# A change to a kernel

A Trainium2 kernel in raw Bass. Each change is traced through the code before it is run; then its result is given, and at the end why.

## The inputs

From the reference program:

~~~python
kernel_name = 'mk_seq_preln_d1_jaxref_r8_92c32f'
~~~

The reference program's inputs, by name, type and shape:

~~~text
L0_attn_x: float32 [16, 256, 128]
L0_attn_norm_w: float32 [128]
L0_attn_op_w: float32 [128, 128]
L0_attn_op_b: float32 [128]
L0_attn_f_in_w: float32 [514, 64]
L0_attn_f_conv_w: float32 [384, 4]
L0_attn_f_conv_b: float32 [384]
L0_attn_f_dt_bias: float32 [2]
L0_attn_f_A_log: float32 [2]
L0_attn_f_D: float32 [2]
L0_attn_f_gnorm_w: float32 [128]
L0_attn_f_outp_w: float32 [64, 128]
L0_attn_b_in_w: float32 [514, 64]
L0_attn_b_conv_w: float32 [384, 4]
L0_attn_b_conv_b: float32 [384]
L0_attn_b_dt_bias: float32 [2]
L0_attn_b_A_log: float32 [2]
L0_attn_b_D: float32 [2]
L0_attn_b_gnorm_w: float32 [128]
L0_attn_b_outp_w: float32 [64, 128]
L0_ffn_gate_w: float32 [64, 128]
L0_ffn_gate_bias: float32 [64]
L0_ffn_Wg: float32 [64, 88, 128]
L0_ffn_Wu: float32 [64, 88, 128]
L0_ffn_Wd: float32 [64, 128, 88]
L0_ffn_Sg: float32 [176, 128]
L0_ffn_Su: float32 [176, 128]
L0_ffn_Sd: float32 [128, 176]
~~~

## The kernel

This version passes the check below. Parts that the changes do not touch are left out, as marked.

~~~python
from contextlib import ExitStack
import concourse.bass as bass
from concourse import mybir
F32 = mybir.dt.float32
F32R = mybir.dt.float32r
ALU = mybir.AluOpType
ACT = mybir.ActivationFunctionType
X = mybir.AxisListType.X
P = 128
B, L, C = 16, 256, 128
T = B * L
HALF = C // 2
JT = L // P
NT = T // P
NHD = 2
HD = 64
LB = L + P
KCONV = 4
E, I, TOPK, NG, TOPG, SCALE = 64, 88, 8, 8, 4, 2.5
EPG = E // NG
SI = 2 * I
RC = E * I // P
SC = -(-SI // P)
NC = RC + SC
TB = 512
NB = T // TB
BT = TB // P
WCOLS = 3 * NC * P
WSTEP = WCOLS // (2 * B)
LAG = 3
HS = 256
EPS = 1e-5
TAPS = (((3, 2), (1, 0)), ((2, 3), (0, 1)))
LOWEST = -3.0e38
NCOL = 2 * (3 * KCONV + 3) + 7 + 4
CW, CB = (0, 15), (12, 27)
NWS = (30, 31)
NWN = 32
DCOL = (33, 34)
GN = (35, 36)
WDT = 37
ROW_DTB, ROW_ALOG, ROW_OPB, ROW_GB, NROW = 0, 4, 8, 8 + C, 8 + C + E
K_SCAN, K_TRI, NK = 0, LB, LB + NG * NG
def bidirectional_mamba_moe(nc, x_d, cols_d, rows_d, inw_d, mo_d, gwt_d, wall_d, const_d, out_d):
    decay_d = nc.dram_tensor("decay_scratch", (2 * NHD, T), F32, kind="Internal").ap()
    x2_d = nc.dram_tensor("x2_scratch", (T, C), F32, kind="Internal").ap()
    with ExitStack() as ctx:
        def sb(name, shape, dt=F32):
            return ctx.enter_context(nc.sbuf_tensor(name, shape, dt))
        def sem(name):
            return ctx.enter_context(nc.semaphore(name))
# ... lines 52 to 57 left out
        h_lo = [sb(f"h_lo{i}", [P, TB], F32R) for i in range(2)]
        gw_hi = sb("gw_hi", [P, E], F32R)
        gw_lo = sb("gw_lo", [P, E], F32R)
        scan_eye = sb("scan_eye", [P, LB])
        ident = scan_eye[:, 0:P]
        tri = sb("tri", [P, NG * NG])
        rows = sb("rows", [P, NROW])
        half_neg = sb("half_neg", [P, NT])
        eps_t = sb("eps_t", [P, BT])
        ones = sb("ones", [P, 1])
        ARENA = 11850
        arena = sb("arena", [P, ARENA])
        used = [0]
        def cut(*shape):
            n = 1
            for s in shape:
                n *= s
            at = used[0]
            used[0] += n
            assert used[0] <= ARENA, used[0]
            v = arena[:, at:at + n]
            if len(shape) == 2:
                return v.rearrange("p (a b) -> p a b", a=shape[0])
            if len(shape) == 3:
                return v.rearrange("p (a b c) -> p a b c", a=shape[0], b=shape[1])
            return v
        cols = cut(NCOL)
        wproj = cut(2, 7, P)
        mo_w = cut(2, P)
        dt_all = cut(NT, 2 * NHD)
        c1 = cut(NT)
        c2 = cut(NT)
        mean_rms = cut(NT, 2)
        xt = [cut(JT, C) for _ in range(2)]
        base = [cut(JT, C) for _ in range(2)]
        u2 = cut(JT, 2 * C)
        stack = [[cut(L + 4) for _ in range(2)] for _ in range(2)]
        szT1 = cut(L)
        shared = used[0]
        decay = [cut(NHD, LB) for _ in range(2)]
        ysqT = [cut(L) for _ in range(2)]
        lmask = [cut(NHD, LB) for _ in range(2)]
        szT = [cut(L), szT1]
        xT = [cut(L) for _ in range(2)]
        bT = [cut(L) for _ in range(2)]
        cT = [cut(L) for _ in range(2)]
        xdt = [cut(JT, NHD, HD) for _ in range(2)]
        yT = [cut(L) for _ in range(2)]
        rms = cut(2 * JT)
        used[0] = shared
        x_ring = cut(4 * BT, C)
        wnat = cut(2, 7, P)
        inw = cut(2, 4, HALF)
        xT_pro = cut(2, TB)
# ... lines 112 to 120 left out
        def x_block(n):
            if n in (4, 5):
                return w_stage[:, n - 4, 0:BT * C].rearrange("p (j c) -> p j c", j=BT)
            at = (n % 6) * BT
            return x_ring[:, at:at + BT, :]
# ... lines 126 to 151 left out
        bank = [ctx.enter_context(nc.psum_tensor(f"bank{i}", [P, 512], F32)) for i in range(8)]
# ... lines 153 to 156 left out
        init_done = sem("init_done")
# ... lines 158 to 169 left out
        mo_copied = sem("mo_copied")
# ... lines 171 to 186 left out
        u_ready = sem("u_ready")
        t_ready = sem("t_ready")
        stack_ready = sem("stack_ready")
        proj_ready = sem("proj_ready")
        silu_ready = sem("silu_ready")
        xtok_ready = sem("xtok_ready")
        g_ready = sem("g_ready")
        xdt_ready = sem("xdt_ready")
        l_ready = sem("l_ready")
        m_ready = sem("m_ready")
        y_ready = sem("y_ready")
        y1_ready = sem("y1_ready")
        y2_ready = sem("y2_ready")
        ysq_ready = sem("ysq_ready")
        ssq_ready = sem("ssq_ready")
        out_ready = sem("out_ready")
        msq_ready = sem("msq_ready")
        rms_ready = sem("rms_ready")
        base_half = sem("base_half")
        base_ready = sem("base_ready")
        x2_half = sem("x2_half")
        x2_ready = sem("x2_ready")
# ... lines 209 to 243 left out
        def sequences(eng, body):
            body(0, 0, 0)
            body(1, 0, 1)
            with eng.Fori(0, B // 2 - 2) as k:
                body(k * 2 + 2, k + 1, 0)
                body(k * 2 + 3, k + 1, 1)
            body(14, 7, 0)
            body(15, 7, 1)
        def blocks(eng, body):
            with eng.Fori(0, NB // 2 - 1) as k:
                body(k * 2, 0, True)
                body(k * 2 + 1, 1, True)
            body(NB - 2, 0, True)
            body(NB - 1, 1, False)
        def last(b, n):
            return isinstance(b, int) and b >= B - n
        def barrier(eng, s):
            eng.sem_inc(s, 1)
            eng.wait_ge(s, 5)
        def bc(ap, axis, n):
            v = ap.unsqueeze(axis)
            shape = list(v.shape)
            shape[axis] = n
            return v.to_broadcast(shape)
        @block.sync
        def _(sp):
            sp.dma_start(cols, cols_d).then_inc(inw_in, 16)
            sp.dma_start(inw, inw_d).then_inc(inw_in, 16)
            x_v = x_d.rearrange("(n p) c -> p n c", p=P)
            for n in range(NB):
# ... lines 274 to 276 left out
                if n == 0:
                    sp.dma_start(scan_eye[:, :], const_d[:, K_SCAN:K_SCAN + LB]).then_inc(eye_in, 16)
                if n == 5:
                    sp.dma_start(rows[:, :], rows_d.partition_broadcast(P).rearrange("p a c -> p (a c)")).then_inc(params_in, 16)
                    sp.dma_start(mo_sb[0:HALF, :, :], mo_d).then_inc(params_in, 16)
                    sp.dma_start(gwt, gwt_d).then_inc(params_in, 16)
# ... lines 283 to 285 left out
            def load_x(b, par):
                sp.dma_start(xt[par], x_seq[:, bass.ds(b, 1), :, :].rearrange("p o j c -> p (o j) c")).then_inc(x_in[par], 16)
            def load_decay(b, d):
                spans = (((1, 1, L - 1), (L + 1, P + 1, P - 1)), ((0, 0, P - 1), (P, 0, L - 1)))[d]
                for col, t, n in spans:
                    src = decay_d[NHD * d:NHD * d + NHD, bass.ds(b * L + t, n)].partition_broadcast(P)
                    sp.dma_start(decay[d][:, :, col:col + n], src).then_inc(decay_in[d], 16)
            def load_w(b, j):
                sp.dma_start(w_stage[:, j, :], wall_d[:, bass.ds(b * (2 * WSTEP) + j * WSTEP, WSTEP)]).then_inc(w_in[j], 16)
# ... lines 295 to 297 left out
            for r in range(2 * NHD):
                sp.dma_start(decay_d[r, :].rearrange("(n t) -> n t", t=P),
                             decT[r:P - (2 * NHD - 1) + r:2 * NHD, :]).then_inc(dec_out, 16)
            load_w(0, 0)
            load_w(0, 1)
            sp.wait_ge(dec_out, 16 * 2 * NHD)
            sp.wait_ge(pads_ready, 8)
            load_decay(0, 0)
            load_decay(0, 1)
            def body(b, half, par):
                if not (isinstance(b, int) and b == 0):
                    for j in range(2):
                        sp.wait_ge(wlo_ready, b * 2 + j - 1)
                        load_w(b, j)
                if not last(b, 2):
                    sp.wait_ge(base_half, b * 2 + 2)
                    sp.wait_ge(u_ready, b * 2 + 2)
                    load_x(b + 2, par)
                if not last(b, 1):
                    for d in range(2):
                        sp.wait_ge(l_ready, b * 2 + d + 1)
                        load_decay(b + 1, d)
                if not (isinstance(b, int) and b == 0):
                    store_x2(b - 1, 1 - par)
            def store_x2(b, par):
                sp.wait_ge(x2_ready, b * 2 + 2)
                sp.dma_start(x2_seq[:, bass.ds(b, 1), :, :].rearrange("p o j c -> p (o j) c"), base[par]).then_inc(x2_out[par], 16)
# ... lines 325 to 332 left out
            def load_x2(n):
                sp.dma_start(x2t, x2_blk[:, bass.ds(n, 1), :, :].rearrange("p o j c -> p (o j) c")).then_inc(x2_in, 16)
            load_x2(0)
            def out_body(n, par, more):
                if more:
                    sp.wait_ge(x2T_ready, n + 1)
                    sp.wait_ge(x3_ready, n * BT + BT)
                    load_x2(n + 1)
                sp.wait_ge(ob_ready, n + 3)
                sp.dma_start(out_blk[:, bass.ds(n, 1), :].rearrange("c o t -> c (o t)"), ob).then_inc(out_sent, 16)
            blocks(sp, out_body)
            sp.wait_ge(out_sent, 16 * NB + 16)
        @block.gpsimd
        def _(pool):
            pool.memset(wnat[:, 0, 6, :], 0.0).then_inc(init_done, 1)
            pool.memset(wnat[:, 1, 6, :], 0.0).then_inc(init_done, 1)
            pool.memset(half_neg[:, :], -0.5).then_inc(init_done, 1)
            pool.memset(ones[:, :], 1.0).then_inc(init_done, 1)
            pool.memset(eps_t[:, :], EPS).then_inc(init_done, 1)
            for par in range(2):
                pool.memset(stack[par][0][:, 0:3], 0.0).then_inc(pads_ready, 1)
                pool.memset(stack[par][1][:, L - 1:L + 2], 0.0).then_inc(pads_ready, 1)
            pool.wait_ge(init_done, 5)
            for n in range(NB):
                pool.wait_ge(mv_ready, n * BT + BT)
                tokens = x_block(n)
                pool.tensor_tensor(tokens, tokens, bc(mv[:, n * BT:n * BT + BT, 0], 2, C), ALU.subtract).then_inc(centered, 1)
            pool.wait_ge(dt_ready, NB)
            for d, (c0, c1_) in enumerate(((0, L), (P - 1, LB - 1))):
                pool.memset(decay[d][:, :, c0:c0 + 1], 0.0).then_inc(pads_ready, 1)
                pool.memset(decay[d][:, :, c1_:c1_ + 1], 0.0).then_inc(pads_ready, 1)
            def y2(b, d):
                pool.wait_ge(y1_ready, b * 2 + d + 1)
                pool.tensor_tensor(yT[d], yT[d], szT[d], ALU.mult).then_inc(y2_ready, 1)
            def rms_factor(b):
                pool.wait_ge(msq_ready, b + 1)
                pool.tensor_tensor(rms, rms, half_neg[:, 0:2 * JT], ALU.pow).then_inc(rms_ready, 1)
            def low_part(b, j):
                pool.wait_ge(whi_ready, b * 2 + j + 1)
                at = bass.ds(b * (2 * WSTEP) + j * WSTEP, WSTEP)
                pool.tensor_tensor(w_lo[:, at], w_stage[:, j, :], w_hi[:, at].bitcast(F32), ALU.subtract).then_inc(wlo_ready, 1)
            def body(b, half, par):
                start = isinstance(b, int) and b == 0
                if not start:
                    y2(b - 1, 1)
                pool.wait_ge(base_half, b * 2 + 2)
                pool.tensor_tensor(base[par], base[par], bc(rows[:, ROW_OPB:ROW_OPB + C], 1, JT), ALU.add).then_inc(base_ready, 1)
                low_part(b, 0)
                if not start:
                    rms_factor(b - 1)
                low_part(b, 1)
                y2(b, 0)
# ... lines 385 to 390 left out
            def rstd2(n):
                pool.wait_ge(mv2_ready, n * BT + BT)
                pool.tensor_tensor(rs2[:, 0, :], mv2[:, :, 1], eps_t[:, :], ALU.add).then_inc(rs2_half, 1)
                pool.wait_ge(rs2_half, n + 1)
                pool.tensor_tensor(rs2[:, 1, :], rs2[:, 0, :], half_neg[:, 0:BT], ALU.pow).then_inc(rs2_ready, 1)
            rstd2(0)
            def hidden(q, c):
                pool.wait_ge(a_ready, q + 1)
                pool.wait_ge(s_ready, q + 1)
                pool.wait_ge(lop_ready, q + 1)
                pool.tensor_tensor(h_t[c % 2][:, 0:HS], a_t[c % 2][:, 0:HS], s_t[c % 2][:, 0:HS], ALU.mult).then_inc(hp_ready, 1)
            hidden(0, 0)
            def blk(n, par, more):
                for c in range(NC):
                    q = n * NC + c
                    if more and c == 8:
                        rstd2(n + 1)
                    if more or c + 1 < NC:
                        hidden(q + 1, c + 1)
                    pool.wait_ge(hhi_ready, q + 1)
                    pool.tensor_tensor(h_lo[c % 2][:, 0:HS], h_t[c % 2][:, 0:HS], h_hi[c % 2][:, 0:HS].bitcast(F32), ALU.subtract).then_inc(lop_ready, 1)
            blocks(pool, blk)
        @block.scalar
        def _(act):
            act.wait_ge(inw_in, 32)
            act.wait_ge(init_done, 2)
            for g in range(3):
                for pair in range(2):
                    for s in range(2):
                        k = CW[1] + KCONV * g + TAPS[1][pair][s]
                        act.activation(wnat[:, 1, 2 * g + pair, HALF * s:HALF * s + HALF], inw[:, 1, 1 + g, :],
                                       ACT.Copy, scale=cols[:, k:k + 1])
            act.activation(wnat[:, 1, 6, HALF:P], inw[:, 1, 0, :], ACT.Copy).then_inc(wnat1_ready, 1)
            for i in range(4):
                act.wait_ge(wT_ready, i + 1)
# ... lines 426 to 431 left out
            for n in range(NB):
                act.wait_ge(xproT_ready, n + 1)
                if n >= 2:
                    act.wait_ge(dt_ready, n - 1)
                act.activation(xT_pro[:, n % 2, :], bank[4 + n % 2][:, :], ACT.Copy).then_inc(xproT_copied, 1)
                if n == NB - 2:
                    act.wait_ge(variance_ready, 1)
                    act.activation(root, variance, ACT.Sqrt).then_inc(root_ready, 1)
            act.wait_ge(params_in, 16 * 4)
            act.activation(ea, rows[:, ROW_ALOG:ROW_ALOG + 2 * NHD], ACT.Exp).then_inc(ea_ready, 1)
            act.activation(gw_hi[:, :], gwt, ACT.Copy).then_inc(gw_ready, 1)
            act.wait_ge(mo_ready, 1)
            for d in range(2):
                ins = act.activation(mo_w[:, d, :], bank[7][:, d * P:d * P + P], ACT.Copy,
                                     scale=cols[:, GN[d]:GN[d] + 1])
            ins.then_inc(mo_copied, 1)
            act.wait_ge(abs_ready, 1)
            act.activation(sp_e, sp_abs, ACT.Exp, scale=-1.0).then_inc(e_ready, 1)
            act.wait_ge(pads_ready, 4)
            def stacks(b, par):
                act.wait_ge(t_ready, b + 1)
                f, r = stack[par]
                T0, T1 = bank[4][:, 0:L], bank[4][:, L:2 * L]
                act.activation(f[0:HALF, 2:2 + L], T0[0:HALF, :], ACT.Copy).then_inc(stack_ready, 1)
                act.activation(f[HALF:P, 3:3 + L], T0[HALF:P, :], ACT.Copy).then_inc(stack_ready, 1)
                act.activation(r[HALF:P, 0:L], T1[HALF:P, :], ACT.Copy).then_inc(stack_ready, 1)
                act.activation(r[0:HALF, 0:L - 1], T1[0:HALF, 1:L], ACT.Copy).then_inc(stack_ready, 1)
            def silus(b, d):
                start = isinstance(b, int) and b == 0
                if not start:
                    act.wait_ge(y1_ready, b * 2 + d - 1)
                    act.wait_ge(xtok_ready, b * 2 + d - 1)
                    act.wait_ge(g_ready, b * 2 + d - 1)
                    act.wait_ge(y2_ready, b * 2 + d - 1)
                act.wait_ge(proj_ready, b * 4 + 2 * d + 1)
                bias = cols[:, CB[d]:CB[d] + 3]
                p0, p1 = bank[2 * d], bank[2 * d + 1]
                act.activation(xT[d], p0[:, 0:L], ACT.Silu, bias=bias[:, 0:1]).then_inc(silu_ready, 1)
                act.activation(bT[d], p0[:, L:2 * L], ACT.Silu, bias=bias[:, 1:2]).then_inc(silu_ready, 1)
                act.wait_ge(proj_ready, b * 4 + 2 * d + 2)
                act.activation(cT[d], p1[:, 0:L], ACT.Silu, bias=bias[:, 2:3]).then_inc(silu_ready, 1)
                act.activation(szT[d], p1[:, L:2 * L], ACT.Silu).then_inc(silu_ready, 1)
            def squares(b, d):
                act.wait_ge(y2_ready, b * 2 + d + 1)
                if not (isinstance(b, int) and b == 0):
                    act.wait_ge(ssq_ready, b)
                act.activation(ysqT[d], yT[d], ACT.Square).then_inc(ysq_ready, 1)
            def residual(b, half, par):
                if isinstance(b, int) and b == 0:
                    act.wait_ge(norm_ready, 1)
                act.wait_ge(x_in[par], half * 16 + 16)
                if not (isinstance(b, int) and b < 2):
                    act.wait_ge(x2_out[par], half * 16)
                for j in range(JT):
                    act.activation(base[par][:, j, :], xt[par][:, j, :], ACT.Identity, bias=c2[:, bass.ds(b * JT + j, 1)],
                                   scale=c1[:, bass.ds(b * JT + j, 1)]).then_inc(base_half, 1)
            def high_part(b, j):
                act.wait_ge(w_in[j], b * 16 + 16)
                act.activation(w_hi[:, bass.ds(b * (2 * WSTEP) + j * WSTEP, WSTEP)], w_stage[:, j, :], ACT.Copy).then_inc(whi_ready, 1)
            stacks(0, 0)
            act.wait_ge(arg_ready, 1)
            act.activation(sp_arg, sp_abs, ACT.Exp, scale=-1.0).then_inc(dec_ready, 1)
            act.wait_ge(decT_ready, 1)
            act.activation(decT, bank[7][:, L:L + P], ACT.Copy).then_inc(decT_copied, 1)
            def body(b, half, par):
                start = isinstance(b, int) and b == 0
                silus(b, 0)
                if not start:
                    squares(b - 1, 0)
                if not last(b, 1):
                    if not start:
                        act.wait_ge(proj_ready, b * 4)
                    stacks(b + 1, 1 - par)
                if not start:
                    squares(b - 1, 1)
                residual(b, half, par)
                high_part(b, 0)
                silus(b, 1)
                high_part(b, 1)
            sequences(act, body)
            squares(15, 0)
            squares(15, 1)
            act.wait_ge(ysq_ready, 2 * B)
            barrier(act, mamba_over)
            def x3_high(n, par):
                act.wait_ge(x3T_ready, n + 1)
                act.activation(x3_hi[par][:, :], bank[6][:, :], ACT.Copy).then_inc(x3hi_ready, 1)
            def x2_copy(n, par):
                act.wait_ge(x2T_ready, n + 1)
                act.wait_ge(ob_ready, n + 1)
                act.activation(x2T[par], bank[7][:, :], ACT.Copy).then_inc(x2T_copied, 1)
            def gate_exp(n):
                act.wait_ge(logits_ready, n + 1)
                act.activation(nexp, bank[6][:, 0:BT * E].rearrange("p (a b) -> p a b", a=BT), ACT.Exp, scale=-1.0).then_inc(nexp_ready, 1)
            def rw_copy(n, par):
                act.wait_ge(rwT_ready, n + 1)
                act.activation(rwb[par], bank[7][:, :], ACT.Copy).then_inc(rwb_ready, 1)
            def silu(q, c):
                act.wait_ge(gate_ready, q + 1)
                act.activation(s_t[c % 2], bank[c % 2][:, :], ACT.Silu).then_inc(s_ready, 1)
            x3_high(0, 0)
            x2_copy(0, 0)
# ... lines 534 to 536 left out
            def blk(n, par, more):
                for c in range(NC):
# ... lines 539 to 552 left out
                    act.wait_ge(down_done, q + 1)
                    act.activation(h_hi[c % 2][:, :], h_t[c % 2], ACT.Copy).then_inc(hhi_ready, 1)
            blocks(act, blk)
        @block.vector
        def _(dve):
            links = [0]
            def link(ins):
                links[0] += 1
                ins.then_inc(link_v, 1)
                dve.wait_ge(link_v, links[0])
            factors = mean_rms.rearrange("p n k -> p (n k)")
            def normed(b, half, par):
                dve.wait_ge(x_in[par], half * 16 + 16)
                for j in range(JT):
                    src = bc(xt[par][:, j, :].rearrange("p (d c) -> p d c", d=2), 2, 2)
                    i = b * JT + j
                    dve.tensor_scalar(u2[:, j, :].rearrange("p (d r c) -> p d r c", d=2, r=2), src,
                                      factors[:, bass.ds(i * 2, 1)], factors[:, bass.ds(i * 2 + 1, 1)],
                                      ALU.subtract, ALU.mult).then_inc(u_ready, 1)
            dve.wait_ge(inw_in, 32)
            dve.wait_ge(init_done, 1)
            for g in range(3):
                for pair in range(2):
# ... lines 576 to 579 left out
            dve.tensor_copy(wnat[:, 0, 6, 0:HALF], inw[:, 0, 0, :]).then_inc(wnat_ready, 1)
            dve.tensor_scalar(wdt, cols[:, WDT:WDT + 2 * NHD], cols[:, NWN:NWN + 1], None, ALU.mult).then_inc(wdt_ready, 1)
            for n in range(NB + 1):
                if n < NB:
# ... lines 584 to 592 left out
            link(dve.tensor_scalar(variance[:, 0, :], var, EPS, None, ALU.add))
            dve.scalar_tensor_tensor(variance[:, 1, :], variance[:, 0, :], EPS, var, ALU.mult, ALU.add).then_inc(variance_ready, 1)
            dve.wait_ge(root_ready, 1)
            link(dve.reciprocal(factor, root))
# ... lines 597 to 629 left out
            def scan(b, d):
                if not (isinstance(b, int) and b == 0):
                    dve.wait_ge(y_ready, b * 2 + d - 1)
                else:
                    dve.wait_ge(pads_ready, 8)
                dve.wait_ge(decay_in[d], b * 32 + 32)
                way = slice(None, None, 1 if d == 0 else -1)
                for h in range(NHD):
                    ins = dve.tensor_tensor_scan(lmask[d][:, h, way], decay[d][:, h, way], scan_eye[:, way],
                                                 0.0, ALU.mult, ALU.add)
                ins.then_inc(l_ready, 1)
            def xdt_step(b, d):
                dve.wait_ge(xtok_ready, b * 2 + d + 1)
                if not (isinstance(b, int) and b == 0):
                    dve.wait_ge(y_ready, b * 2 + d - 1)
                dtv = dt_all.rearrange("p (b j) h -> p b j h", j=JT)[:, bass.ds(b, 1), :, NHD * d:NHD * d + NHD]
                dtv = dtv.rearrange("p o j h -> p (o j) h")
                dve.tensor_tensor(xdt[d], bank[5][:, 0:L].rearrange("p (j h c) -> p j h c", j=JT, h=NHD),
                                  bc(dtv, 3, HD), ALU.mult).then_inc(xdt_ready, 1)
            def m_step(b, d):
                dve.wait_ge(g_ready, b * 2 + d + 1)
                dve.wait_ge(l_ready, b * 2 + d + 1)
                dve.tensor_tensor(lmask[d], bc(bank[6][:, 0:LB], 1, NHD), lmask[d], ALU.mult).then_inc(m_ready, 1)
            def y1(b, d):
                dve.wait_ge(y_ready, b * 2 + d + 1)
                dve.wait_ge(silu_ready, b * 8 + 4 * d + 1)
                if not (isinstance(b, int) and b == 0):
                    dve.wait_ge(out_ready, b)
                    dve.wait_ge(ysq_ready, b * 2)
                dve.scalar_tensor_tensor(yT[d], xT[d], cols[:, DCOL[d]:DCOL[d] + 1], bank[7][:, 0:L],
                                         ALU.mult, ALU.add).then_inc(y1_ready, 1)
            def mean_square(b):
                dve.wait_ge(ssq_ready, b + 1)
                dve.wait_ge(x2_ready, b * 2)
                dve.tensor_scalar(rms, bank[7][:, L:L + 2 * JT], 1.0 / C, EPS, ALU.mult, ALU.add).then_inc(msq_ready, 1)
            def x2_step(b, par):
                dve.wait_ge(out_ready, b + 1)
                dve.wait_ge(rms_ready, b + 1)
                dve.wait_ge(base_ready, b + 1)
                for d in range(2):
                    for j in range(JT):
                        m = d * JT + j
                        dve.scalar_tensor_tensor(base[par][:, j, :], bank[4][:, m * P:m * P + P], rms[:, m:m + 1],
                                                 base[par][:, j, :], ALU.mult, ALU.add)\
                           .then_inc(x2_half if d == 0 else x2_ready, 1)
                    if d == 0:
                        dve.wait_ge(x2_half, b * 2 + 2)
            dve.wait_ge(t_ready, 1)
            normed(1, 0, 1)
            def body(b, half, par):
                start = isinstance(b, int) and b == 0
                scan(b, 0)
                if not start:
                    y1(b - 1, 1)
                scan(b, 1)
                xdt_step(b, 0)
                m_step(b, 0)
                if not start:
                    mean_square(b - 1)
                xdt_step(b, 1)
                m_step(b, 1)
                if not start:
                    x2_step(b - 1, 1 - par)
                y1(b, 0)
                if not last(b, 2):
                    dve.wait_ge(t_ready, b + 2)
                    normed(b + 2, half + 1, par)
            sequences(dve, body)
            y1(15, 1)
            mean_square(15)
            x2_step(15, 1)
            dve.sem_inc(ob_ready, 2)
            dve.sem_inc(lov_ready, 2)
            dve.wait_ge(x2_ready, 2 * B)
            barrier(dve, mamba_over)
            ROUTE = 31
# ... lines 706 to 708 left out
                def rlink(k, ins):
                    ins.then_inc(route_link, 1)
                    dve.wait_ge(route_link, r + k)
# ... lines 712 to 770 left out
            def stats2(n, t0, t1):
                if t0 == 0:
                    dve.wait_ge(x2_in, n * 16 + 16)
                for t in range(t0, t1):
                    dve.bn_stats(st2[:, t, :], x2t[:, t, :]).then_inc(stat2_ready, 1)
            def aggr2(n):
                for t in range(BT):
                    dve.bn_aggr(mv2[:, t, :], st2[:, t, :]).then_inc(mv2_ready, 1)
            def x3_step(n, t0, t1):
                if t0 == 0:
                    dve.wait_ge(rs2_ready, n + 1)
                for t in range(t0, t1):
                    dve.tensor_scalar(x3t[:, t, :], x2t[:, t, :], mv2[:, t, 0:1], rs2[:, 1, t:t + 1],
                                      ALU.subtract, ALU.mult).then_inc(x3_ready, 1)
            def x3_low(n, par):
                dve.wait_ge(x3hi_ready, n + 1)
                dve.tensor_tensor(x3_lo[par][:, :], bank[6][:, :], x3_hi[par][:, :].bitcast(F32), ALU.subtract).then_inc(x3lo_ready, 1)
            def weigh(n, q, c, par):
                dve.wait_ge(up_ready, q + 1)
                if c % NC < RC:
                    if c % NC == 0:
                        dve.wait_ge(rwb_ready, n + 1)
                    dve.tensor_tensor(a_t[c % 2], bank[2 + c % 2][:, :], rwb[par], ALU.mult).then_inc(a_ready, 1)
                else:
                    dve.tensor_copy(a_t[c % 2], bank[2 + c % 2][:, :]).then_inc(a_ready, 1)
            def hidden(q, c):
                dve.wait_ge(a_ready, q + 1)
                dve.wait_ge(s_ready, q + 1)
                dve.wait_ge(lov_ready, q + 1)
                dve.tensor_tensor(h_t[c % 2][:, HS:TB], a_t[c % 2][:, HS:TB], s_t[c % 2][:, HS:TB], ALU.mult).then_inc(hv_ready, 1)
# ... lines 801 to 837 left out
            def blk(n, par, more):
                for c in range(LAG, NC + LAG if more else NC):
                    step(n, c, par, more)
                dve.wait_ge(down_done, n * NC + NC + 2)
                dve.wait_ge(x2T_copied, n + 1)
                dve.wait_ge(out_sent, n * 16 + 16)
                dve.tensor_tensor(ob, bank[4 + par][:, :], x2T[par], ALU.add).then_inc(ob_ready, 1)
            blocks(dve, blk)
        @block.tensor
        def _(pe):
# ... lines 848 to 875 left out
            def decays_turned():
                pe.wait_ge(dec_ready, 1)
                pe.transpose(bank[7][:, L:L + P], sp_arg, ident).then_inc(decT_ready, 1)
            def tokensT(b):
                pe.wait_ge(u_ready, b * 2 + 2)
                for d in range(2):
                    for j in range(JT):
                        ins = pe.transpose(bank[4][:, d * L + j * P:d * L + j * P + P],
                                           u2[:, j, d * C:d * C + C], ident)
                ins.then_inc(t_ready, 1)
            def proj(b, d, par):
                pe.wait_ge(stack_ready, b * 4 + 4)
                if not (isinstance(b, int) and b == 0):
                    pe.wait_ge(silu_ready, b * 8 + 4 * d - 4)
                elif d == 0:
                    pe.wait_ge(wT_copied, 4)
                s = stack[par][d]
                near, far = (s[:, 2:2 + L], s[:, 0:L]) if d == 0 else (s[:, 0:L], s[:, 2:2 + L])
                for half in range(2):
                    if half == 1 and d == 0 and isinstance(b, int) and b == 0:
                        decays_turned()
                    for g in range(2):
                        w = 2 * half + g
                        o = bank[2 * d + half][:, g * L:g * L + L]
                        if w < 3:
                            pe.matmul(o, wproj[:, d, 2 * w, :], near, start=True, stop=False)
                            ins = pe.matmul(o, wproj[:, d, 2 * w + 1, :], far, start=False, stop=True)
                        else:
                            ins = pe.matmul(o, wproj[:, d, 6, :], near, start=True, stop=True)
                    ins.then_inc(proj_ready, 1)
            def scores_of(b, d):
                pe.wait_ge(silu_ready, b * 8 + 4 * d + 3)
                if d or not (isinstance(b, int) and b == 0):
                    pe.wait_ge(m_ready, b * 2 + d)
                    pe.wait_ge(xdt_ready, b * 2 + d)
                G = bank[6]
                for j in range(JT):
                    ins = pe.transpose(bank[5][:, j * P:j * P + P], xT[d][:, j * P:j * P + P], ident)
                ins.then_inc(xtok_ready, 1)
                if d == 0:
                    pe.matmul(G[:, 0:L], bT[d][:, 0:P], cT[d][:, 0:L], start=True, stop=True)
                    ins = pe.matmul(G[:, L:LB], bT[d][:, P:L], cT[d][:, P:L], start=True, stop=True)
                else:
                    pe.matmul(G[:, 0:P], bT[d][:, 0:P], cT[d][:, 0:P], start=True, stop=True)
                    ins = pe.matmul(G[:, P:LB], bT[d][:, P:L], cT[d][:, 0:L], start=True, stop=True)
                ins.then_inc(g_ready, 1)
            def y_of(b, d):
                pe.wait_ge(m_ready, b * 2 + d + 1)
                pe.wait_ge(xdt_ready, b * 2 + d + 1)
                if d or not (isinstance(b, int) and b == 0):
                    pe.wait_ge(y1_ready, b * 2 + d)
                if not (isinstance(b, int) and b == 0):
                    pe.wait_ge(msq_ready, b)
                for h in range(NHD):
                    o = bank[7][HD * h:HD * h + HD, :]
                    m = lmask[d][:, h, :]
                    src, one, both = (0, 0, P) if d == 0 else (1, P, 0)
                    m0 = m[:, 0:L] if d == 0 else m[:, P:LB]
                    m1 = m[:, L:LB] if d == 0 else m[:, 0:P]
                    pe.matmul(o[:, one:one + P], xdt[d][:, src, h, :], m0[:, one:one + P], start=True, stop=True)
                    pe.matmul(o[:, both:both + P], xdt[d][:, src, h, :], m0[:, both:both + P], start=True, stop=False)
                    ins = pe.matmul(o[:, both:both + P], xdt[d][:, 1 - src, h, :], m1, start=False, stop=True)
                ins.then_inc(y_ready, 1)
            def out_of(b):
                pe.wait_ge(y2_ready, b * 2 + 2)
                pe.wait_ge(ysq_ready, b * 2 + 2)
                for d in range(2):
                    for j in range(JT):
                        m = d * JT + j
                        ins = pe.matmul(bank[7][:, L + m:L + m + 1], ysqT[d][:, j * P:j * P + P], ones[:, :], start=True, stop=True)
                ins.then_inc(ssq_ready, 1)
                if not (isinstance(b, int) and b == 0):
                    pe.wait_ge(x2_ready, b * 2)
                if not last(b, 2):
                    pe.wait_ge(stack_ready, b * 4 + 12)
                for d in range(2):
                    for j in range(JT):
                        m = d * JT + j
                        ins = pe.matmul(bank[4][:, m * P:m * P + P], yT[d][:, j * P:j * P + P], mo_w[:, d, :], start=True, stop=True)
                ins.then_inc(out_ready, 1)
            tokensT(0)
            def body(b, half, par):
                start = isinstance(b, int) and b == 0
                proj(b, 0, par)
                if not last(b, 1):
                    if not start:
                        pe.wait_ge(x2_ready, b * 2 - 2)
                    pe.wait_ge(stack_ready, b * 4 + 4)
                    tokensT(b + 1)
                if not start:
                    y_of(b - 1, 1)
                proj(b, 1, par)
                scores_of(b, 0)
                if not start:
                    out_of(b - 1)
                scores_of(b, 1)
                y_of(b, 0)
            sequences(pe, body)
            y_of(15, 1)
            out_of(15)
            pe.sem_inc(down_done, 2)
            pe.wait_ge(out_ready, B)
            barrier(pe, mamba_over)
            def w(kind, c):
                at = (kind * NC + c) * P
                return w_hi[:, at:at + P], w_lo[:, at:at + P]
            def three(o, wk, hi, lo, first, final):
                pe.matmul(o, wk[0], hi, start=first, stop=False)
                pe.matmul(o, wk[1], hi, start=False, stop=False)
                return pe.matmul(o, wk[0], lo, start=False, stop=final)
# ... lines 986 to 1009 left out
            def turn_rw(n):
                pe.wait_ge(rwp_ready, n + 1)
                pe.wait_ge(x2T_copied, n + 1)
                for t in range(BT):
                    ins = pe.transpose(bank[7][:, t * P:t * P + P], rwp[:, t, :], ident)
                ins.then_inc(rwT_ready, 1)
            def gate_up(c, odd, par):
                hi, lo = x3_hi[par][:, :], x3_lo[par][:, :]
                three(bank[2 + odd][:, :], w(1, c), hi, lo, True, True).then_inc(up_ready, 1)
                three(bank[odd][:, :], w(0, c), hi, lo, True, True).then_inc(gate_ready, 1)
            turn(0)
            logits(0, 0)
# ... lines 1022 to 1048 left out
def kernel(**inputs):
# ... lines 1050 to 1052 left out
    a = {k: np.asarray(v) for k, v in inputs.items()}
    def at(name):
        return a["L0_attn_" + name]
    f32 = np.float32
    cols = np.zeros((P, NCOL), f32)
    rows = np.zeros((1, NROW), f32)
    inw = np.zeros((P, 2, 4, HALF), f32)
    mo = np.zeros((HALF, 4, P), f32)
    for d, p in enumerate(("f_", "b_")):
        cols[:, CW[d]:CW[d] + 12] = at(p + "conv_w").reshape(3, P, KCONV).transpose(1, 0, 2).reshape(P, 12)
        cols[:, CB[d]:CB[d] + 3] = at(p + "conv_b").reshape(3, P).T
        own = slice(HALF * d, HALF * d + HALF)
        cols[:HALF, NWS[d]] = at("norm_w")[own]
        cols[HALF:, NWS[d]] = at("norm_w")[own]
        for h in range(NHD):
            cols[HD * h:HD * h + HD, DCOL[d]] = at(p + "D")[h]
        cols[:, GN[d]] = at(p + "gnorm_w")
        cols[own, WDT + NHD * d:WDT + NHD * d + NHD] = at(p + "in_w")[4 * P:, :].T
        inw[:, d] = at(p + "in_w")[:4 * P].reshape(4, P, HALF).transpose(1, 0, 2)
        rows[0, ROW_DTB + NHD * d:ROW_DTB + NHD * d + NHD] = at(p + "dt_bias")
        rows[0, ROW_ALOG + NHD * d:ROW_ALOG + NHD * d + NHD] = at(p + "A_log")
        mo[:, 2 * d] = at(p + "outp_w")
        mo[:, 2 * d + 1] = at("op_w").T[own]
    cols[:, NWN] = at("norm_w")
    rows[0, ROW_OPB:ROW_OPB + C] = at("op_b")
    rows[0, ROW_GB:ROW_GB + E] = a["L0_ffn_gate_bias"]
    wall = np.zeros((P, 3, NC * P), f32)
    for k, (routed, shared) in enumerate((("Wg", "Sg"), ("Wu", "Su"))):
# ... lines 1081 to 1097 left out
    args = [nc.dram_tensor("in_" + k, v.shape, mybir.dt.from_np(v.dtype), kind="ExternalInput").ap() for k, v in arrays.items()]
    args.append(nc.dram_tensor("out_0", (C, T), F32, kind="ExternalOutput").ap())
# ... lines 1100 to 1103 left out
~~~

## The check

Each version is built for the chip and then run in the instruction-level simulator with its race detector on. The run must end, and the outputs must be finite and agree with the reference within bounds. A version can fail by a data race, a semaphore race, a deadlock, NaN or inf, wrong values, a read of memory that it has not written, or a refusal by the build. The simulator fills memory that was never written with NaN and refuses most reads of bytes that still belong to an earlier tile. The race detector takes semaphore waits and drains, with what follows from them, as order. Queue order serves between TensorE's matmuls and transposes, except in the row-tile case below; on another engine it does not order a compute instruction's write after an earlier compute instruction's read, whatever the distance. It also counts as data races, when nothing orders them, two engines on one PSUM bank and 32-partition quadrant, reads included; two matmuls from different row tiles of one tiling mode into one bank and quadrant; and two Pool instructions in which different Q7 cores both read or both write the same 16 partitions, the cores being counted from each operand's start partition. A wait on an engine's compute instruction covers its earlier compute instructions. Most reads of SBUF or PSUM bytes last written under another tensor's name are refused, padding included.

## Change 1, to the kernel above

~~~diff
--- before.py
+++ after.py
@@ -32,14 +32,13 @@
 EPS = 1e-5
 TAPS = (((3, 2), (1, 0)), ((2, 3), (0, 1)))
 LOWEST = -3.0e38
-NCOL = 2 * (3 * KCONV + 3) + 7 + 4
+NCOL = 2 * (3 * KCONV + 3) + 5 + 4
 CW, CB = (0, 15), (12, 27)
 NWS = (30, 31)
 NWN = 32
-DCOL = (33, 34)
-GN = (35, 36)
-WDT = 37
-ROW_DTB, ROW_ALOG, ROW_OPB, ROW_GB, NROW = 0, 4, 8, 8 + C, 8 + C + E
+GN = (33, 34)
+WDT = 35
+ROW_DTB, ROW_ALOG, ROW_D, ROW_OPB, ROW_GB, NROW = 0, 4, 8, 12, 12 + C, 12 + C + E
 K_SCAN, K_TRI, NK = 0, LB, LB + NG * NG
 def bidirectional_mamba_moe(nc, x_d, cols_d, rows_d, inw_d, mo_d, gwt_d, wall_d, const_d, out_d):
     decay_d = nc.dram_tensor("decay_scratch", (2 * NHD, T), F32, kind="Internal").ap()
@@ -64,7 +63,6 @@
         rows = sb("rows", [P, NROW])
         half_neg = sb("half_neg", [P, NT])
         eps_t = sb("eps_t", [P, BT])
-        ones = sb("ones", [P, 1])
         ARENA = 11850
         arena = sb("arena", [P, ARENA])
         used = [0]
@@ -92,17 +90,19 @@
         base = [cut(JT, C) for _ in range(2)]
         u2 = cut(JT, 2 * C)
         stack = [[cut(L + 4) for _ in range(2)] for _ in range(2)]
-        szT1 = cut(L)
+        sz1 = cut(JT, C)
+        squared = cut(C)
+        sums = [cut(2 * JT) for _ in range(2)]
         shared = used[0]
         decay = [cut(NHD, LB) for _ in range(2)]
-        ysqT = [cut(L) for _ in range(2)]
+        yT = cut(2 * JT, P)
         lmask = [cut(NHD, LB) for _ in range(2)]
-        szT = [cut(L), szT1]
+        sz = [cut(JT, C), sz1]
         xT = [cut(L) for _ in range(2)]
         bT = [cut(L) for _ in range(2)]
         cT = [cut(L) for _ in range(2)]
         xdt = [cut(JT, NHD, HD) for _ in range(2)]
-        yT = [cut(L) for _ in range(2)]
+        y = [cut(JT, C) for _ in range(2)]
         rms = cut(2 * JT)
         used[0] = shared
         x_ring = cut(4 * BT, C)
@@ -197,8 +197,9 @@
         y_ready = sem("y_ready")
         y1_ready = sem("y1_ready")
         y2_ready = sem("y2_ready")
-        ysq_ready = sem("ysq_ready")
         ssq_ready = sem("ssq_ready")
+        yT_ready = sem("yT_ready")
+        yT_copied = sem("yT_copied")
         out_ready = sem("out_ready")
         msq_ready = sem("msq_ready")
         rms_ready = sem("rms_ready")
@@ -260,6 +261,8 @@
         def barrier(eng, s):
             eng.sem_inc(s, 1)
             eng.wait_ge(s, 5)
+        def heads(ap, h):
+            return ap.rearrange("p (j h c) -> p j h c", j=JT, h=NHD)[:, :, h, :]
         def bc(ap, axis, n):
             v = ap.unsqueeze(axis)
             shape = list(v.shape)
@@ -347,12 +350,11 @@
             pool.memset(wnat[:, 0, 6, :], 0.0).then_inc(init_done, 1)
             pool.memset(wnat[:, 1, 6, :], 0.0).then_inc(init_done, 1)
             pool.memset(half_neg[:, :], -0.5).then_inc(init_done, 1)
-            pool.memset(ones[:, :], 1.0).then_inc(init_done, 1)
             pool.memset(eps_t[:, :], EPS).then_inc(init_done, 1)
             for par in range(2):
                 pool.memset(stack[par][0][:, 0:3], 0.0).then_inc(pads_ready, 1)
                 pool.memset(stack[par][1][:, L - 1:L + 2], 0.0).then_inc(pads_ready, 1)
-            pool.wait_ge(init_done, 5)
+            pool.wait_ge(init_done, 4)
             for n in range(NB):
                 pool.wait_ge(mv_ready, n * BT + BT)
                 tokens = x_block(n)
@@ -363,7 +365,7 @@
                 pool.memset(decay[d][:, :, c1_:c1_ + 1], 0.0).then_inc(pads_ready, 1)
             def y2(b, d):
                 pool.wait_ge(y1_ready, b * 2 + d + 1)
-                pool.tensor_tensor(yT[d], yT[d], szT[d], ALU.mult).then_inc(y2_ready, 1)
+                pool.tensor_tensor(y[d], y[d], sz[d], ALU.mult).then_inc(y2_ready, 1)
             def rms_factor(b):
                 pool.wait_ge(msq_ready, b + 1)
                 pool.tensor_tensor(rms, rms, half_neg[:, 0:2 * JT], ALU.pow).then_inc(rms_ready, 1)
@@ -459,7 +461,6 @@
             def silus(b, d):
                 start = isinstance(b, int) and b == 0
                 if not start:
-                    act.wait_ge(y1_ready, b * 2 + d - 1)
                     act.wait_ge(xtok_ready, b * 2 + d - 1)
                     act.wait_ge(g_ready, b * 2 + d - 1)
                     act.wait_ge(y2_ready, b * 2 + d - 1)
@@ -470,12 +471,19 @@
                 act.activation(bT[d], p0[:, L:2 * L], ACT.Silu, bias=bias[:, 1:2]).then_inc(silu_ready, 1)
                 act.wait_ge(proj_ready, b * 4 + 2 * d + 2)
                 act.activation(cT[d], p1[:, 0:L], ACT.Silu, bias=bias[:, 2:3]).then_inc(silu_ready, 1)
-                act.activation(szT[d], p1[:, L:2 * L], ACT.Silu).then_inc(silu_ready, 1)
-            def squares(b, d):
+                act.activation(sz[d], p1[:, L:2 * L].rearrange("p (j c) -> p j c", j=JT), ACT.Silu).then_inc(silu_ready, 1)
+            def squares(b, d, par):
                 act.wait_ge(y2_ready, b * 2 + d + 1)
+                if not (isinstance(b, int) and b < 2):
+                    act.wait_ge(msq_ready, b - 1)
+                for j in range(JT):
+                    m = d * JT + j
+                    act.activation(squared, y[d][:, j, :], ACT.Square, accum_out=sums[par][:, m:m + 1]).then_inc(ssq_ready, 1)
+            def y_copy(b):
+                act.wait_ge(yT_ready, b + 1)
                 if not (isinstance(b, int) and b == 0):
-                    act.wait_ge(ssq_ready, b)
-                act.activation(ysqT[d], yT[d], ACT.Square).then_inc(ysq_ready, 1)
+                    act.wait_ge(out_ready, b)
+                act.activation(yT, bank[4][:, :].rearrange("p (m t) -> p m t", t=P), ACT.Copy).then_inc(yT_copied, 1)
             def residual(b, half, par):
                 if isinstance(b, int) and b == 0:
                     act.wait_ge(norm_ready, 1)
@@ -497,21 +505,24 @@
                 start = isinstance(b, int) and b == 0
                 silus(b, 0)
                 if not start:
-                    squares(b - 1, 0)
+                    squares(b - 1, 0, 1 - par)
                 if not last(b, 1):
                     if not start:
                         act.wait_ge(proj_ready, b * 4)
                     stacks(b + 1, 1 - par)
                 if not start:
-                    squares(b - 1, 1)
+                    squares(b - 1, 1, 1 - par)
                 residual(b, half, par)
                 high_part(b, 0)
                 silus(b, 1)
+                if not start:
+                    y_copy(b - 1)
                 high_part(b, 1)
             sequences(act, body)
-            squares(15, 0)
-            squares(15, 1)
-            act.wait_ge(ysq_ready, 2 * B)
+            squares(15, 0, 1)
+            squares(15, 1, 1)
+            y_copy(15)
+            act.wait_ge(yT_copied, B)
             barrier(act, mamba_over)
             def x3_high(n, par):
                 act.wait_ge(x3T_ready, n + 1)
@@ -644,7 +655,7 @@
                     dve.wait_ge(y_ready, b * 2 + d - 1)
                 dtv = dt_all.rearrange("p (b j) h -> p b j h", j=JT)[:, bass.ds(b, 1), :, NHD * d:NHD * d + NHD]
                 dtv = dtv.rearrange("p o j h -> p (o j) h")
-                dve.tensor_tensor(xdt[d], bank[5][:, 0:L].rearrange("p (j h c) -> p j h c", j=JT, h=NHD),
+                dve.tensor_tensor(xdt[d], bank[5][:, d * L:d * L + L].rearrange("p (j h c) -> p j h c", j=JT, h=NHD),
                                   bc(dtv, 3, HD), ALU.mult).then_inc(xdt_ready, 1)
             def m_step(b, d):
                 dve.wait_ge(g_ready, b * 2 + d + 1)
@@ -652,16 +663,18 @@
                 dve.tensor_tensor(lmask[d], bc(bank[6][:, 0:LB], 1, NHD), lmask[d], ALU.mult).then_inc(m_ready, 1)
             def y1(b, d):
                 dve.wait_ge(y_ready, b * 2 + d + 1)
-                dve.wait_ge(silu_ready, b * 8 + 4 * d + 1)
                 if not (isinstance(b, int) and b == 0):
-                    dve.wait_ge(out_ready, b)
-                    dve.wait_ge(ysq_ready, b * 2)
-                dve.scalar_tensor_tensor(yT[d], xT[d], cols[:, DCOL[d]:DCOL[d] + 1], bank[7][:, 0:L],
-                                         ALU.mult, ALU.add).then_inc(y1_ready, 1)
-            def mean_square(b):
-                dve.wait_ge(ssq_ready, b + 1)
+                    dve.wait_ge(yT_ready, b)
+                    dve.wait_ge(ssq_ready, b * 2 * JT)
+                for h in range(NHD):
+                    at = ROW_D + NHD * d + h
+                    ins = dve.scalar_tensor_tensor(heads(y[d].rearrange("p j c -> p (j c)"), h), heads(bank[5][:, d * L:d * L + L], h),
+                                                   rows[:, at:at + 1], heads(bank[7][:, d * L:d * L + L], h), ALU.mult, ALU.add)
+                ins.then_inc(y1_ready, 1)
+            def mean_square(b, par):
+                dve.wait_ge(ssq_ready, b * 2 * JT + 2 * JT)
                 dve.wait_ge(x2_ready, b * 2)
-                dve.tensor_scalar(rms, bank[7][:, L:L + 2 * JT], 1.0 / C, EPS, ALU.mult, ALU.add).then_inc(msq_ready, 1)
+                dve.tensor_scalar(rms, sums[par], 1.0 / C, EPS, ALU.mult, ALU.add).then_inc(msq_ready, 1)
             def x2_step(b, par):
                 dve.wait_ge(out_ready, b + 1)
                 dve.wait_ge(rms_ready, b + 1)
@@ -685,7 +698,7 @@
                 xdt_step(b, 0)
                 m_step(b, 0)
                 if not start:
-                    mean_square(b - 1)
+                    mean_square(b - 1, 1 - par)
                 xdt_step(b, 1)
                 m_step(b, 1)
                 if not start:
@@ -696,7 +709,7 @@
                     normed(b + 2, half + 1, par)
             sequences(dve, body)
             y1(15, 1)
-            mean_square(15)
+            mean_square(15, 1)
             x2_step(15, 1)
             dve.sem_inc(ob_ready, 2)
             dve.sem_inc(lov_ready, 2)
@@ -901,16 +914,19 @@
                             pe.matmul(o, wproj[:, d, 2 * w, :], near, start=True, stop=False)
                             ins = pe.matmul(o, wproj[:, d, 2 * w + 1, :], far, start=False, stop=True)
                         else:
-                            ins = pe.matmul(o, wproj[:, d, 6, :], near, start=True, stop=True)
+                            for j in range(JT):
+                                ins = pe.matmul(o[:, j * P:j * P + P], near[:, j * P:j * P + P], wproj[:, d, 6, :], start=True, stop=True)
                     ins.then_inc(proj_ready, 1)
             def scores_of(b, d):
                 pe.wait_ge(silu_ready, b * 8 + 4 * d + 3)
                 if d or not (isinstance(b, int) and b == 0):
                     pe.wait_ge(m_ready, b * 2 + d)
-                    pe.wait_ge(xdt_ready, b * 2 + d)
+                if not (isinstance(b, int) and b == 0):
+                    pe.wait_ge(y1_ready, b * 2 + d - 1)
                 G = bank[6]
                 for j in range(JT):
-                    ins = pe.transpose(bank[5][:, j * P:j * P + P], xT[d][:, j * P:j * P + P], ident)
+                    at = d * L + j * P
+                    ins = pe.transpose(bank[5][:, at:at + P], xT[d][:, j * P:j * P + P], ident)
                 ins.then_inc(xtok_ready, 1)
                 if d == 0:
                     pe.matmul(G[:, 0:L], bT[d][:, 0:P], cT[d][:, 0:L], start=True, stop=True)
@@ -922,28 +938,20 @@
             def y_of(b, d):
                 pe.wait_ge(m_ready, b * 2 + d + 1)
                 pe.wait_ge(xdt_ready, b * 2 + d + 1)
-                if d or not (isinstance(b, int) and b == 0):
-                    pe.wait_ge(y1_ready, b * 2 + d)
                 if not (isinstance(b, int) and b == 0):
-                    pe.wait_ge(msq_ready, b)
+                    pe.wait_ge(y1_ready, b * 2 + d - 1)
+                elif d == 0:
+                    pe.wait_ge(mo_copied, 1)
+                blocks_of = ((0, 0, 0), (1, 0, 1), (2, 1, 1)) if d == 0 else ((0, 0, 0), (1, 1, 0), (2, 1, 1))
                 for h in range(NHD):
-                    o = bank[7][HD * h:HD * h + HD, :]
-                    m = lmask[d][:, h, :]
-                    src, one, both = (0, 0, P) if d == 0 else (1, P, 0)
-                    m0 = m[:, 0:L] if d == 0 else m[:, P:LB]
-                    m1 = m[:, L:LB] if d == 0 else m[:, 0:P]
-                    pe.matmul(o[:, one:one + P], xdt[d][:, src, h, :], m0[:, one:one + P], start=True, stop=True)
-                    pe.matmul(o[:, both:both + P], xdt[d][:, src, h, :], m0[:, both:both + P], start=True, stop=False)
-                    ins = pe.matmul(o[:, both:both + P], xdt[d][:, 1 - src, h, :], m1, start=False, stop=True)
+                    for place, src, to in blocks_of:
+                        at = d * L + to * P + h * HD
+                        alone = to == d
+                        ins = pe.matmul(bank[7][:, at:at + HD], lmask[d][:, h, place * P:place * P + P], xdt[d][:, src, h, :],
+                                        start=alone or place == d, stop=alone or place == d + 1)
                 ins.then_inc(y_ready, 1)
-            def out_of(b):
+            def turn_y(b):
                 pe.wait_ge(y2_ready, b * 2 + 2)
-                pe.wait_ge(ysq_ready, b * 2 + 2)
-                for d in range(2):
-                    for j in range(JT):
-                        m = d * JT + j
-                        ins = pe.matmul(bank[7][:, L + m:L + m + 1], ysqT[d][:, j * P:j * P + P], ones[:, :], start=True, stop=True)
-                ins.then_inc(ssq_ready, 1)
                 if not (isinstance(b, int) and b == 0):
                     pe.wait_ge(x2_ready, b * 2)
                 if not last(b, 2):
@@ -951,7 +959,14 @@
                 for d in range(2):
                     for j in range(JT):
                         m = d * JT + j
-                        ins = pe.matmul(bank[4][:, m * P:m * P + P], yT[d][:, j * P:j * P + P], mo_w[:, d, :], start=True, stop=True)
+                        ins = pe.transpose(bank[4][:, m * P:m * P + P], y[d][:, j, :], ident)
+                ins.then_inc(yT_ready, 1)
+            def out_of(b):
+                pe.wait_ge(yT_copied, b + 1)
+                for d in range(2):
+                    for j in range(JT):
+                        m = d * JT + j
+                        ins = pe.matmul(bank[4][:, m * P:m * P + P], yT[:, m, :], mo_w[:, d, :], start=True, stop=True)
                 ins.then_inc(out_ready, 1)
             tokensT(0)
             def body(b, half, par):
@@ -967,11 +982,14 @@
                 proj(b, 1, par)
                 scores_of(b, 0)
                 if not start:
+                    turn_y(b - 1)
+                scores_of(b, 1)
+                if not start:
                     out_of(b - 1)
-                scores_of(b, 1)
                 y_of(b, 0)
             sequences(pe, body)
             y_of(15, 1)
+            turn_y(15)
             out_of(15)
             pe.sem_inc(down_done, 2)
             pe.wait_ge(out_ready, B)
@@ -1064,13 +1082,12 @@
         own = slice(HALF * d, HALF * d + HALF)
         cols[:HALF, NWS[d]] = at("norm_w")[own]
         cols[HALF:, NWS[d]] = at("norm_w")[own]
-        for h in range(NHD):
-            cols[HD * h:HD * h + HD, DCOL[d]] = at(p + "D")[h]
         cols[:, GN[d]] = at(p + "gnorm_w")
         cols[own, WDT + NHD * d:WDT + NHD * d + NHD] = at(p + "in_w")[4 * P:, :].T
         inw[:, d] = at(p + "in_w")[:4 * P].reshape(4, P, HALF).transpose(1, 0, 2)
         rows[0, ROW_DTB + NHD * d:ROW_DTB + NHD * d + NHD] = at(p + "dt_bias")
         rows[0, ROW_ALOG + NHD * d:ROW_ALOG + NHD * d + NHD] = at(p + "A_log")
+        rows[0, ROW_D + NHD * d:ROW_D + NHD * d + NHD] = at(p + "D")
         mo[:, 2 * d] = at(p + "outp_w")
         mo[:, 2 * d + 1] = at("op_w").T[own]
     cols[:, NWN] = at("norm_w")
~~~

### Trace

1. Diff, in order.
- Columns: `NCOL` goes 41 to 39, `DCOL` goes, `GN`=(33,34), `WDT`=35. `ROW_D`=8, `ROW_OPB`=12, `NROW`=12+C+E.
- SBUF: `ones` goes. `sz1`, `squared`, `sums` are cut before `shared`; `yT`, `sz`, `y` replace `ysqT`, `szT`, the old `yT`.
- Semaphores: `ysq_ready` goes; `yT_ready`, `yT_copied` arrive. Helper `heads`.
- Pool: one memset fewer, `init_done` 4; `y2` works on `y`, `sz`.
- ACT: `silus` loses a y1 wait; `squares` accumulates into `sums`; `y_copy` reads bank 4.
- DVE: `xdt_step` reads bank 5 at `d*L`; `y1` reads banks 5 and 7; `mean_square` reads `sums`.
- PE: z is projected token-major; `scores_of` writes bank 5 at `d*L`; `y_of` writes bank 7 at `d*L`; `turn_y` is new; `out_of` uses `yT`.
- Host: D moves to `rows`.

2. Constants. 30+5+4=39, and WDT spans 35..38, which fits. `rows[0, 8+2d:10+2d]` takes two values of D, ending at 12=`ROW_OPB`. DVE's first read of `rows` in `y1(0,0)` follows `y_ready`, which follows `silu_ready`, which ACT issues after `act.wait_ge(params_in, 16 * 4)`. Closed.

3. Space. Permanent cuts: 39+1792+256+128+32+32+64+512+512+512+1040+256+128+8=5311 words, against 5177 before. The overlay of the sequence phase is 6404 words, ending at 11715 of 11850. The prologue cuts at lines 112 to 120 are left out, so their total cannot be formed. Within the overlay every offset is unchanged.

4. `init_done`. Pool itself makes the four increments and waits for 4; ACT waits 2, DVE 1 in printed lines. These close.

5. Z projection. `near[:, j*P:j*P+P]` is lhsT and `wproj[:, d, 6, :]` rhs, so the output is [token, channel] at columns L+j·128. `sz[d]` reads it as (j c). Layouts agree.

6. `y_of` values. Old d=0: src 0 mask columns 0:P to token block 0, P:2P to block 1; src 1 mask 2P:3P to block 1. The table (0,0,0),(1,0,1),(2,1,1) agrees. Old d=1: src 1 P:2P to 0, 2P:3P to 1, src 0 0:P to 0; its table agrees too. What about the flags?
- d=0: place 0 is alone, start true. Place 1: `place == d` is false, start false. Its columns' written bits were cleared by place 0's start over the whole bank, so it overwrites. Place 2 adds. By the written bits alone, the values come out right.
- d=1: place 0 (to 0): alone false, 0==1 false, start false. Place 1 (to 0): 1==1, start true. It overwrites the columns that place 0 has just filled.
So in the backward direction the src 0 to token block 0 term is lost. The Trainium skill's PSUM page says the first matmul flag overwrites its outputs. That is a value fault in every sequence.

7. `y1` operands. in0 is `heads(bank[5]...)`, in1 is `heads(bank[7]...)`: two PSUM tensor inputs to one VectorE instruction. The Trainium skill's PSUM page allows at most one, and says the second reads as zeros with no error reported. The scan term or its equivalent would be lost on the chip. Whether the build refuses it is not stated.

8. Bank 5 ordering. It now has readers at two times: `xdt_step(b,d)` and later `y1(b,d)`. Does `scores_of(b,1)` meet `xdt_step(b,0)`? It waits `m_ready` 2b+1, and `m_step(b,0)` follows `xdt_step(b,0)` on DVE, so the wait covers the read. Closed.

9. Does `scores_of(b,0)` meet `y1(b-1,1)`? Take b=1. PE order: `proj(1,0)`, `tokensT(2)`, `y_of(0,1)`, `proj(1,1)`, `scores_of(1,0)`. The last transposes into `bank[5][:, 0:256]`. Its waits:
- `silu_ready` 8+3=11, from `silus(1,0)`, which itself waits `xtok_ready`, `g_ready`, `y2_ready` at 1.
- `m_ready` 2, from `m_step(0,1)`, before `y1(0,1)` on DVE.
- `pe.wait_ge(y1_ready, b * 2 + d - 1)` = 1, that is `y1(0,0)`.
`y1(0,1)` is the second increment, and reads `bank[5][:, 256:512]` over all partitions after `y_ready` 2.
Earlier PE waits: `tokensT(2)` takes `u_ready` 6, from `normed(2)` in DVE body 0; `proj(1,1)` takes `silu_ready` 8. Neither reaches DVE body 1's `y1(0,1)`. Columns are disjoint, but bank and quadrants are one.

10. Middle trip b=7: the waits are y1 13, m 14, silu 59, while the reader is y1 number 14. Last, b=15: y1 29 against reader number 30. `turn_y(14)`, whose `y2_ready` 30 would cover it, is issued only after `scores_of(15,0)`. The pair stays unordered each time.

11. Bank 7. `y_of(b,1)` against `y1(b,0)`: it waits `y1_ready` 2b, short of 2b+1. For b up to 13, `tokensT(b+2)` waits `u_ready` 2b+6, given by `normed(b+2)` after `y1(b,0)`, which covers it. For b=14, body 15 has no `tokensT`; m_ready 30 and y1_ready 28 leave `y1(14,0)` (number 29) unordered. `y_of(15,1)` waits 30 while `y1(15,0)` is number 31: open too.

12. Old prologue contents of bank 7: ACT's mo and decT copies precede `silus(0,0)`, and PE's `silu_ready` 3 covers both. Closed.

13. `turn_y`, `y_copy`, `out_of` at b=1: transposes wait y2 4, x2 2, stack 16; ACT copies at `yT_ready` 2 with `out_ready` 1; `out_of(1)` waits `yT_copied` 2. ACT's `silus(2,1)` precedes `y_copy(1)`, and PE's `scores_of(2,1)` needs that, `m_ready` 5 and `y1_ready` 4. No cycle. `x2_step(1)` comes after `m_step(2,1)` and needs `out_ready` 2, which PE reaches. `sums[par]` reuse waits `msq_ready` b-1. Closed.

14. Weighing. The bank 5 pair first arises in body 1 on every schedule, as an ordering gap the race detector counts. The lost accumulation of step 6 is certain. A build refusal of the two PSUM inputs remains possible, without a stated rule that the builder checks it. The forecast is a data race on bank 5 between PE's `scores_of(1,0)` and DVE's `y1(0,1)`.

Verdict before the run: it fails with a data race (chance of passing: 3 in 100).

### Result

The version was refused by the build.

~~~text
AssertionError: scalar_tensor_tensor: in0 and in1 cannot both be in PSUM; an instruction reads at most one non-scalar input from PSUM (copy one to SBUF first)
  line 710, in _: sequences(dve, body)
  line 246, in sequences: body(0, 0, 0)
  line 706, in body: y1(b, 0)
  line 671, in y1: ins = dve.scalar_tensor_tensor(heads(y[d].rearrange("p j c -> p (j c)"), h), heads(bank[5][:, d * L:d * L + L], h),
~~~

## Trying a fix

Step 7 already found the fault the message names: in `y1(0, 0)`, in0 is the `heads(bank[5]...)` view and in1 the `heads(bank[7]...)` view, both in PSUM. The repair must leave one PSUM input per instruction. Steps 6, 9, 10 and 11 name the flag and bank ordering slips that the same patch mends.

~~~diff
--- before.py
+++ after.py
@@ -662,6 +662,5 @@
                 dve.wait_ge(l_ready, b * 2 + d + 1)
                 dve.tensor_tensor(lmask[d], bc(bank[6][:, 0:LB], 1, NHD), lmask[d], ALU.mult).then_inc(m_ready, 1)
-            def y1(b, d):
-                dve.wait_ge(y_ready, b * 2 + d + 1)
+            def skip_part(b, d):
                 if not (isinstance(b, int) and b == 0):
                     dve.wait_ge(yT_ready, b)
@@ -669,7 +668,10 @@
                 for h in range(NHD):
                     at = ROW_D + NHD * d + h
-                    ins = dve.scalar_tensor_tensor(heads(y[d].rearrange("p j c -> p (j c)"), h), heads(bank[5][:, d * L:d * L + L], h),
-                                                   rows[:, at:at + 1], heads(bank[7][:, d * L:d * L + L], h), ALU.mult, ALU.add)
-                ins.then_inc(y1_ready, 1)
+                    dve.tensor_scalar(heads(y[d].rearrange("p j c -> p (j c)"), h), heads(bank[5][:, d * L:d * L + L], h),
+                                      rows[:, at:at + 1], None, ALU.mult)
+            def y1(b, d):
+                dve.wait_ge(y_ready, b * 2 + d + 1)
+                dve.tensor_tensor(y[d], bank[7][:, d * L:d * L + L].rearrange("p (j c) -> p j c", j=JT), y[d],
+                                  ALU.add).then_inc(y1_ready, 1)
             def mean_square(b, par):
                 dve.wait_ge(ssq_ready, b * 2 * JT + 2 * JT)
@@ -697,8 +699,10 @@
                 scan(b, 1)
                 xdt_step(b, 0)
+                skip_part(b, 0)
                 m_step(b, 0)
                 if not start:
                     mean_square(b - 1, 1 - par)
                 xdt_step(b, 1)
+                skip_part(b, 1)
                 m_step(b, 1)
                 if not start:
@@ -939,7 +943,7 @@
                 pe.wait_ge(m_ready, b * 2 + d + 1)
                 pe.wait_ge(xdt_ready, b * 2 + d + 1)
-                if not (isinstance(b, int) and b == 0):
-                    pe.wait_ge(y1_ready, b * 2 + d - 1)
-                elif d == 0:
+                if d or not (isinstance(b, int) and b == 0):
+                    pe.wait_ge(y1_ready, b * 2 + d)
+                else:
                     pe.wait_ge(mo_copied, 1)
                 blocks_of = ((0, 0, 0), (1, 0, 1), (2, 1, 1)) if d == 0 else ((0, 0, 0), (1, 1, 0), (2, 1, 1))
@@ -949,5 +953,5 @@
                         alone = to == d
                         ins = pe.matmul(bank[7][:, at:at + HD], lmask[d][:, h, place * P:place * P + P], xdt[d][:, src, h, :],
-                                        start=alone or place == d, stop=alone or place == d + 1)
+                                        start=alone or place == 1 - d, stop=alone or place == 2 - d)
                 ins.then_inc(y_ready, 1)
             def turn_y(b):
~~~

Each VectorE instruction now has one PSUM input. `skip_part` precedes `m_step`, so `m_ready` orders its bank 5 reads before `scores_of`, and through `y_ready` its write of `y[d]` before `y1`. `y_of` waits for every earlier `y1`, and its flags start the first term. `skip_part` waits for `turn_y(b-1)`, which needs nothing after it on VectorE, so no cycle forms. Open risks are left-out waits on `init_done`, and `squared`, which ScalarE overwrites without a wait. Chance of passing: 76 in 100.

The patched version failed with a data race.

~~~text
RaceCondition: Single-core race (core 0)
WRITE(arena) without proper synchronization with prior op WRITE(arena) which is Activation instruction #68, but this WRITE is only synchronized with Activation instructions through #63.
Prior Instruction I-1940 : ACT Activation wait:S[y2_ready]>=1 out=[dt.float32@arena_set+5175:[[11850, 128], [1, 128]], dt.float32@arena_set+5303:[[11850, 128], [1, 1]]] in=[dt.float32@arena_set+11199:[[11850, 128], [1, 128]], 0, 1, 0] func=ActivationFunctionType.Square  update:S[ssq_ready]++1
Current Instruction I-1941 : ACT Activation out=[dt.float32@arena_set+5175:[[11850, 128], [1, 128]], dt.float32@arena_set+5304:[[11850, 128], [1, 1]]] in=[dt.float32@arena_set+11327:[[11850, 128], [1, 128]], 0, 1, 0] func=ActivationFunctionType.Square  update:S[ssq_ready]++1
~~~

### A second try, on top of the first

The run shows the first fault gone: the build accepts `y1`, and another fault of change 1 now shows. Instructions I-1940 and I-1941 are the two ScalarE `Square` activations of `squares(0, 0, ...)`, j = 0 and 1. Their accumulator outputs differ, at 5303 and 5304 in `sums`, but both write all 128 columns of `squared` at arena offset 5175. I-1941 has no wait, so it is synchronised only through Activation instruction #63, while the earlier write is #68. The line that writes each square to the one `squared` buffer sets this off; the same reuse recurs across d and b. Each activation has to wait for the previous write. `ssq_ready` already counts them, so before activation m of sequence b a wait for `b * 2 * JT + m` suffices, with no further space; the first of all needs none.

~~~diff
--- before.py
+++ after.py
@@ -479,4 +479,6 @@
                 for j in range(JT):
                     m = d * JT + j
+                    if m or not (isinstance(b, int) and b == 0):
+                        act.wait_ge(ssq_ready, b * 2 * JT + m)
                     act.activation(squared, y[d][:, j, :], ACT.Square, accum_out=sums[par][:, m:m + 1]).then_inc(ssq_ready, 1)
             def y_copy(b):
~~~

Each wait asks for exactly the increments that ScalarE itself issued earlier, four per sequence, so it cannot deadlock, and it orders every write of `squared` after the one before. Reuse of `sums` stays ordered by `msq_ready`, `yT` by `out_ready` and `sz` by `y2_ready`. No space or semaphore is added. What remains is a later race or a wrong value in the new sequence phase that this early stop hid, or a left-out wait on `init_done`. Chance of passing: 84 in 100.

The patched version passed the check.

The run confirms the ordered writes of `squared` and correct results from the whole version; it was not run on a chip, and no run tested the flag and bank hunks alone. The patch cures the build fault and keeps the token-major layout. It gives up `y1`'s fused multiply-add and the looser bank 7 wait. Nothing reads `squared`, so the waits of the second try change no value and serve only to satisfy the check. By reading alone, with no run to show it, the `y1_ready` wait in `scores_of` can go, since `y1` no longer reads bank 5.

## Why change 1 failed

The rule that decides is that a VectorE instruction reads at most one tensor from PSUM; it is in the message and on the Trainium skill's PSUM page. Before the change, `y1` took `xT[d]` from SBUF. The second fault's rule: the race detector wants a wait between two overlapping ScalarE writes, even into scratch. The old `squares` wrote `ysqT[d]` and waited for `ssq_ready`.

On a chip. The build refuses this version, so no program exists and nothing reaches a chip.

The trace in hindsight. Step 7 found the pair of PSUM inputs and the limit, then left it with "Whether the build refuses it is not stated". Step 14 ranked it below a data race. The check lists a refusal by the build among the ways to fail, and the build precedes the simulator, so that order should have put the refusal first.

Step 13 closed the reuse of `sums` but did not ask about `squared`, which every activation in `squares` overwrites. The first try's forecast named that risk and left it in place; its run then failed there.

The faults of steps 6, 9, 10 and 11 hold on recount, though no run showed any of them. In the patched version `y_of` waits for `b * 2 + d`, and `place == 1 - d` puts the start flag on the first term. The `m_ready` wait now covers the last read of bank 5.

To carry over. When a change moves an operand of a two-input VectorE instruction into PSUM, count its non-scalar PSUM inputs. Two of them in a `scalar_tensor_tensor` are refused at build, ahead of any race or wrong value that the same version holds. Then check scratch outputs too: a buffer that nothing reads still needs order between its writes under this check.
